# A change to a kernel

A Trainium2 kernel in Tile for eight cores. Each change is traced through the code before it is run; then its result is given, and at the end why.

## The inputs

From the reference program:

~~~python
kernel_name = 'mk_seq_preln_d1_jaxref_r8_a8cc95'
~~~

The reference program's inputs, by name, type and shape, before any split over the cores:

~~~text
L0_attn_x: bfloat16 [1, 2048, 256]
L0_attn_w_qkv: bfloat16 [384, 256]
L0_attn_w_proj: bfloat16 [256, 256]
L0_attn_q_gain: bfloat16 [16]
L0_ffn_w_router: bfloat16 [256, 8]
L0_ffn_w1: bfloat16 [8, 256, 176]
L0_ffn_w2: bfloat16 [8, 176, 256]
L0_ffn_w3: bfloat16 [8, 256, 176]
L0_ffn_ws1: bfloat16 [256, 352]
L0_ffn_ws2: bfloat16 [352, 256]
L0_ffn_ws3: bfloat16 [256, 352]
~~~

## The kernel

This version passes the check below. Parts that the changes do not touch are left out, as marked.

~~~python
import numpy as np
import ml_dtypes
import concourse.bass as bass
import concourse.tile as tile
from concourse import mybir
F32 = mybir.dt.float32
BF16 = mybir.dt.bfloat16
F16 = mybir.dt.float16
ACT = mybir.ActivationFunctionType
ALU = mybir.AluOpType
AX = mybir.AxisListType
T, D, H, KV, HD = 2048, 256, 16, 4, 16
E, F, FS = 8, 176, 352
HID = E * F + FS
NHT = 14
RMS_EPS = 1.1920929e-07
LN_EPS = 1e-5
SHIFT = 10.0
GMAX = 2.4
NEG = -30000.0
class Bank:
    def __init__(self, cls):
        self.cls, self.idx, self.left = cls, None, 0
class Direct:
    def __init__(self):
        self.turn = 0
    def op(self, eng, dur, fn, r=(), w=(), banks=(), pr=0.0, cols=0):
        for b in banks:
            if b.idx is None:
                b.idx = 3 + self.turn
                self.turn = (self.turn + 1) % 3
        fn()
class Sched:
    LAT = {"PE": 0, "DVE": 70, "ACT": 95, "POOL": 70}
    def __init__(self, nm, ns):
        self.ops, self.writer, self.readers = [], {}, {}
        self.free = {"m": list(range(nm)), "s": list(range(ns))}
        self.at, self.warm, self.first, self.guard = {}, None, 1e9, None
    def load(self, name, t):
        self.at[name] = t
    def op(self, eng, dur, fn, r=(), w=(), banks=(), pr=0.0, cols=0):
        o = dict(eng=eng, dur=dur, fn=fn, pr=(pr, len(self.ops)), deps={}, t0=0, banks=list(banks), cols=cols, end=None, attn=False, give=None)
        for x in r:
            if x in self.writer:
                o["deps"][self.writer[x]] = True
            if x in self.at:
                o["t0"] = max(o["t0"], self.at[x])
            self.readers.setdefault(x, []).append(len(self.ops))
        for x in list(w) + list(banks):
            if x in self.at:
                o["t0"] = max(o["t0"], self.at[x])
            raw = x in banks
            if x in self.writer:
                o["deps"].setdefault(self.writer[x], raw)
            for k in self.readers.get(x, ()):
                if k != len(self.ops):
                    o["deps"].setdefault(k, False)
            self.writer[x], self.readers[x] = len(self.ops), []
        for b in banks:
            b.left += 1
        self.ops.append(o)
    def run(self):
        now = {"PE": 0.0, "DVE": 0.0, "ACT": 0.0, "POOL": 0.0}
        todo = {e: [k for k, o in enumerate(self.ops) if o["eng"] == e] for e in now}
        order, ticks, release = [], {}, []
        t = 0.0
        while any(todo.values()):
            release.sort(key=lambda q: q[0])
            while release and release[0][0] <= t:
                _, b = release.pop(0)
                self.free[b.cls].append(b.idx)
            nxt = [q[0] for q in release]
            for e in now:
                if now[e] > t:
                    nxt.append(now[e])
                    continue
                best, soon = None, []
                for k in todo[e]:
                    o = self.ops[k]
                    if best is not None and self.ops[best]["pr"] <= o["pr"]:
                        continue
                    ready = o["t0"]
                    for d, raw in o["deps"].items():
                        p = self.ops[d]
                        if p["end"] is None:
                            ready = None
                            break
                        lat = (self.LAT[e] if raw else 0) if p["eng"] == e else 185
                        ready = max(ready, p["end"] + lat)
                    if ready is None:
                        continue
                    need = [b for b in o["banks"] if b.idx is None]
                    if need and not self.free[need[0].cls]:
                        rel = [q[0] for q in release if q[1].cls == need[0].cls]
                        if not rel:
                            continue
                        ready = max(ready, min(rel))
                    if ready > t:
                        nxt.append(ready)
                        soon.append((o["pr"], ready))
                        continue
# ... lines 102 to 118 left out
                for b in o["banks"]:
                    if b.idx is None:
                        b.idx = self.free[b.cls].pop(0)
                dur = o["dur"]
                if e == "PE":
                    tk = int(t // 3413)
                    dur = dur / (2.0 if ticks.get(tk - 1, 0) >= 3060 else 1.2)
                    ticks[tk] = ticks.get(tk, 0) + o["cols"]
                if o["attn"]:
                    self.first = min(self.first, t)
                o["end"] = now[e] = t + dur
                nxt.append(now[e])
                order.append((t, best))
                if o["give"]:
                    release.append((now[e] + 200, o["give"]))
                    nxt.append(now[e] + 200)
                for b in o["banks"]:
                    b.left -= 1
                    if b.left == 0:
                        release.append((now[e], b))
                        nxt.append(now[e])
            nxt = [q for q in nxt if q > t]
            assert nxt or not any(todo.values()), "scheduler stuck"
            if nxt:
                t = min(nxt)
        for _, k in sorted(order, key=lambda q: q[0]):
            if isinstance(k, tuple):
                k[0](k[1])
            else:
                if self.guard and self.ops[k]["attn"]:
                    self.guard()
                    self.guard = None
                self.ops[k]["fn"]()
        return max(o["end"] for o in self.ops)
def input_shard_spec():
    return {}
def _rope():
    inv = (np.float32(1.0) / np.float32(10000.0) ** (np.arange(0, HD, 2, dtype=np.float32) / np.float32(HD))).astype(np.float32)
    fr = np.outer(np.arange(T, dtype=np.float32), inv).astype(np.float32)
    c, s = np.cos(fr).astype(np.float32), np.sin(fr).astype(np.float32)
    return np.concatenate([c, c, s, -s], axis=1)
def kernel(tc, ins, outs):
    nc = tc.nc
# ... lines 162 to 181 left out
    blob = np.concatenate([qtab_np.reshape(8, 128, 64), ktab_np.reshape(8, 128, 64), np.ascontiguousarray(ma).view(np.float32).reshape(8, 128, 64)], axis=2)
# ... lines 183 to 189 left out
    ET = mybir.EngineType
    with ExitStack() as st:
        cst = st.enter_context(tc.tile_pool(name="cst", bufs=1))
        psp = st.enter_context(tc.tile_pool(name="psp", bufs=1, space=bass.MemoryType.PSUM))
        NS, NM = 2, 3
        ps = [psp.tile([128, 1024], F32, name=f"ps{i}") for i in range(NS)]
        pm = [psp.tile([128, 512], F32, name=f"pm{i}") for i in range(NM)]
        pm.append(psp.tile([128, 512], F32, name="pm3"))
        pm += [ps[1][:, 0:512], ps[1][:, 512:1024]]
        py = pm[3][:, 0:272].rearrange("p (h d) -> p h d", h=16)
        w_sb = cst.tile([128, 3, 256], BF16, name="w_sb")
        x_k = cst.tile([128, 2, 256], BF16, name="x_k")
        x_own = cst.tile([128, 2, 256], BF16, name="x_own")
        cids = cst.tile([128, 320], F16, name="cids")
        idh = cids[:, 0:128]
        idb = cids[:, 128:256].bitcast(BF16)
        mbs = cids[:, 256:320].rearrange("p (g j) -> p g j", g=4)
        idf = cst.tile([128, 128], F32, name="idf")
        blob = cst.tile([128, 192], F32, name="blob")
# ... lines 209 to 211 left out
        gq = cst.tile([128, 16], BF16, name="gq")
        wp_sb = cst.tile([128, 2, 256], BF16, name="wp_sb")
        wr_sb = cst.tile([128, 2, 8], BF16, name="wr_sb")
        sel_sb = cst.tile([9, NHT * 128], BF16, name="sel_sb")
        w1_sb = cst.tile([128, 2, NHT * 128], BF16, name="w1_sb")
        w3_sb = cst.tile([128, 2, NHT * 128], BF16, name="w3_sb")
        w2_sb = cst.tile([128, NHT, 256], BF16, name="w2_sb")
        wv = wqkv.rearrange("(t p) d -> p t d", p=128)
        xv = x.rearrange("(b p c) d -> c p b d", b=2, p=128, c=8)
        with tc.manual_schedule(engines={ET.SP}):
# ... lines 222 to 230 left out
        S = Sched(NM, NS)
# ... lines 232 to 234 left out
        def T(shape, dt=F32):
            uid[0] += 1
            return cst.tile(shape, dt, name=f"t{uid[0]}")
        def V(bank, shape, dt=F32):
            t = (ps if bank.cls == "s" else pm)[bank.idx]
            ap = t[:] if dt == F32 else t[:].bitcast(dt)
            n = 1
            for q in shape:
                n *= q
            ap = ap[:, 0:n]
            if len(shape) == 1:
                return ap
            names = "abcd"[:len(shape)]
            return ap.rearrange(f"p ({' '.join(names)}) -> p {' '.join(names)}", **dict(zip(names[1:], shape[1:])))
        def dve(n, fn, mode=1, **kw):
            S.op("DVE", 66 + n / (0.96 * mode), fn, **kw)
        def act(n, fn, psum=True, ptr=0, **kw):
            S.op("ACT", (50 if psum else 93) + 0.833 * n + 93 * ptr, fn, **kw)
        def pool(dur, fn, **kw):
            S.op("POOL", dur, fn, **kw)
        def pe(cols, fn, kpart=1.0, **kw):
            S.op("PE", sum(max(c, 30) for c in cols), fn, cols=sum(cols) * kpart, **kw)
        v, a, p, te = nc.vector, nc.scalar, nc.gpsimd, nc.tensor
        tt, ts, stt = v.tensor_tensor, v.tensor_scalar, v.scalar_tensor_tensor
        def table(name, w, **kw):
            S.op("ACT", 1283, lambda: a.preload_act_table_set(name), w=w, **kw)
        def rsqrt(o, n, name, pr, tab="tab6"):
            act(n, lambda: a.activation(out=o, in_=o, func=ACT.Ln), psum=False, r=[name, tab], w=[name], pr=pr)
            act(n, lambda: a.activation(out=o, in_=o, func=ACT.Exp, scale=-0.5), psum=False, r=[name, tab], w=[name], pr=pr)
        ones = T([128, 128], BF16)
        ks, vs, kts = T([128, 256], F16), T([128, 136], F16), T([128, 256], F16)
        scrap = T([1, 16], F16)
        kva, vva = T([128, 8, 256], F16), T([128, 8, 136], F16)
        qpad = [T([128, 4, 4, 32], F16) for _ in range(2)]
        QTb = [[T([128, 4, 128], F16) for _ in range(4)] for _ in range(2)]
# ... lines 270 to 272 left out
        WT = [T([128, 2, 128], BF16) for _ in range(3)]
# ... lines 274 to 282 left out
        ks4 = ks.rearrange("p (i h d) -> p i h d", i=2, h=4)
        vs4 = vs.rearrange("p (i h d) -> p i h d", i=2, h=4)
        for i, val in enumerate((1.0, 0.5, -0.5)):
            dve(1, lambda i=i, val=val: v.memset(c3[:, i:i + 1], val), w=["c3"], pr=-50)
        dve(128, lambda: v.memset(ks[:], 0.0), w=["ks"], pr=-50)
        dve(8, lambda: v.memset(ks4[:, :, :, 16:17], 1.0), w=["ks"], pr=-50)
        dve(8, lambda: v.memset(vs4[:, :, :, 16:17], 1.0), w=["vs"], pr=-50)
        for h in range(4):
            dve(256, lambda h=h: v.memset(QTb[0][h][:], 0.0), w=[f"QTb0{h}"], pr=-50)
        pool(450, lambda: p.memset(qpad[0][:], 0.0), w=["qpad0"], pr=-50)
        pool(450, lambda: p.memset(qpad[1][:], 0.0), w=["qpad1"], pr=-50)
        for b in range(2):
            pool(80, lambda b=b: p.memset(cb[b][:, 8:16], 0.5 if b == 0 else 1.0), w=[f"cb{b}"], pr=-49)
        class Ternary:
            def __init__(self, src, n, nm, tok, pr, diag_act=True, late=0):
                q2 = 2 * n
                sv = src.rearrange("p t (g k) -> p (t g) k", g=2)
                self.nm = nm
                sb, sf, s3 = T([128, q2], BF16), T([128, q2]), T([128, 3, q2])
                self.a, self.q, self.dg = T([128, q2, 128], BF16), T([128, q2, 128], BF16), T([128, q2, 128], BF16)
                dve(256 * n, lambda: v.tensor_reduce(out=sf[:], in_=sv, axis=AX.X, op=ALU.add, apply_absolute_value=True), r=[tok], w=[nm + "sf"], pr=pr)
                dve(4, lambda: ts(out=sb[:], in0=sf[:], scalar1=1.0 / 128, scalar2=1e-8, op0=ALU.mult, op1=ALU.max), r=[nm + "sf"], w=[nm + "sb"], pr=pr)
                dve(12, lambda: tt(out=s3[:], in0=sb[:, None, :].to_broadcast([128, 3, q2]), in1=c3[:, :, None].to_broadcast([128, 3, q2]), op=ALU.mult), r=[nm + "sb", "c3"], w=[nm + "s3"], pr=pr)
                for i in range(q2):
                    pi = pr + late * (i // 2)
                    S.op("DVE", 163, lambda i=i: ts(out=self.a[:, i, :], in0=sv[:, i, :], scalar1=s3[:, 1, i:i + 1], scalar2=None, op0=ALU.is_gt),
                         r=[tok, nm + "s3"], w=[f"{nm}a{i}"], pr=pi)
                    S.op("DVE", 163, lambda i=i: ts(out=self.q[:, i, :], in0=sv[:, i, :], scalar1=s3[:, 2, i:i + 1], scalar2=-1.0, op0=ALU.is_lt, op1=ALU.mult),
                         r=[tok, nm + "s3"], w=[f"{nm}q{i}"], pr=pi)
                    if diag_act:
                        S.op("ACT", 293, lambda i=i: a.mul(out=self.dg[:, i, :], in_=idb, mul=s3[:, 0, i:i + 1]), r=["cids", nm + "s3"], w=[f"{nm}d{i}"], pr=pi)
                    else:
                        pool(300, lambda i=i: p.tensor_scalar(out=self.dg[:, i, :], in0=idb, scalar1=s3[:, 0, i:i + 1], scalar2=None, op0=ALU.mult),
                             r=["cids", nm + "s3"], w=[f"{nm}d{i}"], pr=pi)
            def transpose(self, bank, u, pr):
                def f():
                    pt = V(bank, (2, 128))
                    for k in range(2):
                        te.matmul(out=pt[:, k, :], lhsT=self.a[:, 2 * u + k, :], rhs=self.dg[:, 2 * u + k, :], start=True, stop=False)
                        te.matmul(out=pt[:, k, :], lhsT=self.q[:, 2 * u + k, :], rhs=self.dg[:, 2 * u + k, :], start=False, stop=True)
                pe([128] * 4, f, r=[f"{self.nm}{x}{2 * u + k}" for x in "aqd" for k in range(2)], banks=[bank], pr=pr)
        def w_rows(tn, t, pr, u=0, cp="ACT"):
            bk = Bank("m")
            tn.transpose(bk, u, pr)
            if cp == "ACT":
                act(256, lambda: a.copy(out=WT[t][:], in_=V(bk, (2, 128))), banks=[bk], w=[f"WT{t}"], pr=pr)
            else:
                dve(256, lambda: v.tensor_copy(out=WT[t][:], in_=V(bk, (2, 128))), banks=[bk], w=[f"WT{t}"], pr=pr)
        def centred(src, tok, mv, dst, cols, nm, pr, cp, prc=None):
            bs, xc = T([128, 6]), T([128, 256], F16)
            dve(256, lambda: v.bn_stats(out=bs[:], in_=src), r=[tok], w=[nm + "bs"], pr=pr)
            dve(6, lambda: v.bn_aggr(out=mv, in_=bs[:]), r=[nm + "bs"], w=[nm + "mv"], pr=pr)
            S.op("DVE", 230, lambda: ts(out=xc[:], in0=src, scalar1=mv[:, 0:1], scalar2=None, op0=ALU.subtract), r=[tok, nm + "mv"], w=[nm + "xc"], pr=pr)
            bx = Bank("m")
            pe([128] * 2, lambda: [te.transpose(out=V(bx, (2, 128), F16)[:, k, :], in_=xc[:, 128 * k:128 * (k + 1)], identity=idh) for k in range(2)],
               r=[nm + "xc", "cids"], banks=[bx], pr=pr)
            f = lambda e_: (lambda: e_(out=dst[:, :, cols], in_=V(bx, (2, 128), F16)))
            if cp == "ACT":
                act(256, f(a.copy), banks=[bx], w=[nm + "xT"], pr=pr)
            else:
                dve(256, f(v.tensor_copy), mode=2, banks=[bx], w=[nm + "xT"], pr=pr)
        def rope_ops(eng, dst, src, tab, n, hh, nm, r, w, banks, pr, tabtok):
            ra, rb = T([128, n, hh, 16]), T([128, n, hh, 16])
            N = n * hh * 16
            cc = tab[:, :, None, 0:16].to_broadcast([128, n, hh, 16])
            s1 = tab[:, :, None, 16:24].to_broadcast([128, n, hh, 8])
            s2 = tab[:, :, None, 24:32].to_broadcast([128, n, hh, 8])
            E_ = {"DVE": v, "POOL": p}[eng]
            d = (lambda q: 66 + q / 0.96) if eng == "DVE" else (lambda q: 140 + 2.11 * q)
            S.op(eng, d(N), lambda: E_.tensor_tensor(out=ra[:], in0=src(), in1=cc, op=ALU.mult), r=r + [tabtok], w=[nm + "ra"], banks=banks, pr=pr)
            S.op(eng, d(N / 2), lambda: E_.tensor_tensor(out=rb[:, :, :, 0:8], in0=src()[:, :, :, 8:16], in1=s1, op=ALU.mult), r=r + [tabtok], w=[nm + "rb1"], banks=banks, pr=pr)
            S.op(eng, d(N / 2), lambda: E_.tensor_tensor(out=rb[:, :, :, 8:16], in0=src()[:, :, :, 0:8], in1=s2, op=ALU.mult), r=r + [tabtok], w=[nm + "rb2"], banks=banks, pr=pr)
            S.op(eng, d(N), lambda: E_.tensor_tensor(out=dst, in0=ra[:], in1=rb[:], op=ALU.add), r=[nm + "ra", nm + "rb1", nm + "rb2"], w=w, pr=pr)
        def kv_own(pr):
            nm = "k"
            mv, ev, ss = T([128, 2, 2]), T([128, 2]), T([128, 2, 5])
            for t in range(2):
                centred(x_k[:, t, :], "x_k", mv[:, t, :], xkT, slice(128 * t, 128 * t + 128), f"kb{t}", pr, ("ACT", "DVE")[t])
            bk = Bank("m")
            o = lambda: V(bk, (2, 128))
            def mm(t):
                for k in range(2):
                    te.matmul(out=o()[:, t, :], lhsT=xkT[:, k, 128 * t:128 * (t + 1)], rhs=WT[2][:, k, :], start=(t == k == 0), stop=(k == 1), skip_group_check=True)
            for t in range(2):
                pe([128] * 2, lambda t=t: mm(t), r=[f"kb{t}xT", "WT2"], banks=[bk], pr=pr)
            mvt = ["kb0mv", "kb1mv"]
            dve(2, lambda: ts(out=ev[:], in0=mv[:, :, 1], scalar1=LN_EPS, scalar2=RMS_EPS, op0=ALU.add, op1=ALU.mult), r=mvt, w=["kev"], pr=pr + 1)
            dve(2, lambda: ts(out=ss[:, :, 4], in0=mv[:, :, 1], scalar1=LN_EPS, scalar2=1.0 / 256, op0=ALU.add, op1=ALU.mult), r=mvt, w=["krs"], pr=pr + 1)
            sq, kr = T([128, 2, 64]), T([128, 2, 4, 16])
            act(128, lambda: a.activation(out=sq[:], in_=o()[:, :, 0:64], func=ACT.Square, scale=0.25), banks=[bk], w=["ksq"], pr=pr)
            rope_ops("DVE", kr[:], lambda: o()[:, :, 0:64].rearrange("p t (h d) -> p t h d", h=4), ktab, 2, 4, nm, [], ["kr"], [bk], pr, "blob")
            dve(128, lambda: v.tensor_reduce(out=ss[:, :, 0:4], in_=sq.rearrange("p t (h d) -> p t h d", h=4), axis=AX.X, op=ALU.add), r=["ksq"], w=["krs"], pr=pr)
            dve(8, lambda: tt(out=ss[:, :, 0:4], in0=ss[:, :, 0:4], in1=ev[:, :, None].to_broadcast([128, 2, 4]), op=ALU.add), r=["krs", "kev"], w=["krs"], pr=pr)
            rsqrt(ss[:], 10, "krs", pr)
            dve(128, lambda: tt(out=ks4[:, :, :, 0:16], in0=kr[:], in1=ss[:, :, 0:4, None].to_broadcast([128, 2, 4, 16]), op=ALU.mult), r=["kr", "krs"], w=["ks"], pr=pr)
            dve(128, lambda: tt(out=vs4[:, :, :, 0:16], in0=o()[:, :, 64:128].rearrange("p t (h d) -> p t h d", h=4),
                                in1=ss[:, :, 4:5, None].to_broadcast([128, 2, 4, 16]), op=ALU.mult), r=["krs"], banks=[bk], w=["vs"], pr=pr + 0.3)
            kt = Bank("m")
            pe([128] * 2, lambda: [te.transpose(out=V(kt, (2, 128), F16)[:, i, :], in_=ks[:, 128 * i:128 * (i + 1)], identity=idh) for i in range(2)],
               r=["ks", "cids"], banks=[kt], pr=pr)
            dve(256, lambda: v.tensor_copy(out=kts[:], in_=V(kt, (256,), F16)), mode=2, banks=[kt], w=["kts"], pr=pr)
            def share():
                with tc.collective(replica_groups=[list(range(8))], shared_outs=[kva[:], vva[:]], sems=2) as cc:
                    rk, rv_ = cc.sems
                    cc.remote_dma_broadcast_einops(kva[:], kts[:], remote_sem=rk, repeat="R p f -> S p R f")
                    cc.remote_dma_broadcast_einops(vva[:], vs[:], remote_sem=rv_, repeat="R p f -> S p R f")
                    cc.wait_inc(rk, 16, acquire=[kva[:]])
                    cc.wait_inc(rv_, 16, acquire=[vva[:]])
            def late_loads():
                nc.sync.dma_start(out=scrap[:], in_=kva[0:1, 0, 0:16])
                nc.sync.dma_start(out=wp_sb[:], in_=wproj.rearrange("(t p) d -> p t d", p=128))
                nc.sync.dma_start(out=wr_sb[:], in_=wr.rearrange("(k p) e -> p k e", p=128))
                nc.sync.dma_start(out=idf[:], in_=idf_d[:, :])
                nc.sync.dma_start(out=sel_sb[:], in_=sel_d[:, :])
                for wsb, we, wsh in ((w1_sb, w1, ws1), (w3_sb, w3, ws3)):
                    for k in range(2):
                        nc.sync.dma_start(out=wsb[:, k, 0:E * F].rearrange("p (e f) -> p e f", e=E),
                                          in_=we[:, 128 * k:128 * (k + 1), :].rearrange("e p f -> p e f"))
                    nc.sync.dma_start(out=wsb[:, :, E * F:HID], in_=wsh.rearrange("(k p) f -> p k f", p=128))
                nc.sync.dma_start(out=w2_sb[:, 0:11, :], in_=w2[:, :, :].flatten_outer_dims().rearrange("(t p) d -> p t d", p=128))
                nc.sync.dma_start(out=w2_sb[:, 11:13, :], in_=ws2[0:256, :].rearrange("(t p) d -> p t d", p=128))
                nc.sync.dma_start(out=w2_sb[0:96, 13, :], in_=ws2[256:352, :])
            def share_and_load():
                share()
                late_loads()
            pool(2500, share_and_load, r=["kts", "vs"], w=["kva"], pr=pr)
        qev, qmv = T([128, 2]), T([128, 2, 2])
        def q_stats(b, pr):
            centred(x_own[:, b, :], "x_own", qmv[:, b, :], xoT, slice(128 * b, 128 * b + 128), f"qb{b}", pr, ("ACT", "DVE")[b])
            dve(1, lambda: ts(out=qev[:, b:b + 1], in0=qmv[:, b, 1:2], scalar1=LN_EPS, scalar2=RMS_EPS, op0=ALU.add, op1=ALU.mult), r=[f"qb{b}mv"], w=[f"qev{b}"], pr=pr)
        def q_block(b, h0, h1, pr, early):
            nh = h1 - h0
            N = 64 * nh
            nm = f"q{b}{h0}"
            bk = Bank("m")
            def mm(u):
                t = h0 // 2 + u
                o = V(bk, (N,))[:, 128 * u:128 * (u + 1)]
                for k in range(2):
                    te.matmul(out=o, lhsT=xoT[:, k, 128 * b:128 * (b + 1)], rhs=WT[t][:, k, :], start=(u == k == 0), stop=(k == 1), skip_group_check=True)
            for u in range(N // 128):
                pe([128] * 2, lambda u=u: mm(u), r=[f"qb{b}xT", f"WT{h0 // 2 + u}"], banks=[bk], pr=pr)
            sq, ss, qr = T([128, N]), T([128, 4 * nh]), T([128, 1, 4 * nh, 16])
            act(N, lambda: a.activation(out=sq[:], in_=V(bk, (N,)), func=ACT.Square, scale=0.25), banks=[bk], w=[nm + "sq"], pr=pr)
            rope_ops("DVE", qr[:], lambda: V(bk, (1, 4 * nh, 16)), qtab[:, b:b + 1, :], 1, 4 * nh, nm, [], [nm + "qr"], [bk], pr, "blob")
            dve(N, lambda: v.tensor_reduce(out=ss[:], in_=sq.rearrange("p (h d) -> p h d", d=16), axis=AX.X, op=ALU.add), r=[nm + "sq"], w=[nm + "ss"], pr=pr)
            S.op("DVE", 80, lambda: ts(out=ss[:], in0=ss[:], scalar1=qev[:, b:b + 1], scalar2=None, op0=ALU.add), r=[nm + "ss", f"qev{b}"], w=[nm + "ss"], pr=pr)
            rsqrt(ss[:], 4 * nh, nm + "ss", pr)
            dve(4 * nh, lambda: tt(out=ss[:], in0=ss[:], in1=g4[:, 4 * h0:4 * h1], op=ALU.mult), r=[nm + "ss", "g4"], w=[nm + "ss"], pr=pr)
            dve(N, lambda: tt(out=qpad[b][:, :, h0:h1, 0:16].rearrange("p g h d -> p h g d"), in0=qr[:, 0].rearrange("p (h g) d -> p h g d", h=nh),
                              in1=ss.rearrange("p (h g) -> p h g", h=nh)[:, :, :, None].to_broadcast([128, nh, 4, 16]), op=ALU.mult),
                r=[nm + "qr", nm + "ss"], w=[f"qpad{b}"], pr=pr)
            qt = Bank("m")
            def tr():
                q_ = V(qt, (4, 128), F16)
                for g in range(4):
                    te.transpose(out=q_[:, g, :], in_=qpad[b][:, g, :, :].rearrange("p h d -> p (h d)"), identity=idh)
            pe([128] * 4, tr, r=[f"qpad{b}", "cids"], banks=[qt], pr=pr)
            for h in range(h0, h1):
                cp = lambda f, h=h: (lambda: f(out=QTb[b][h][32 * h:32 * h + 32], in_=V(qt, (4, 128), F16)[32 * h:32 * h + 32]))
                if early and h % 2 == 1:
                    act(512, cp(a.copy), banks=[qt], w=[f"QTb{b}{h}"], pr=pr)
                else:
                    dve(512, cp(v.tensor_copy), mode=2, banks=[qt], w=[f"QTb{b}{h}"], pr=pr)
        steps = [(0, t, hp) for hp in range(2) for t in range(4)] + [(0, t, None) for t in range(4, 8)]
        steps += [(1, t, hp) for t in range(12) for hp in range(2)] + [(1, t, None) for t in range(12, 16)]
        lastav = {0: [n for n, q in enumerate(steps) if q[0] == 0][-1], 1: len(steps) - 1}
        lastexp = [0]
        def attn_step(n):
            b, t, hp = steps[n]
            i = t - 8 * b
            lo = 16 * i if i >= 0 else 0
            w_ = 128 - lo
            bk = Bank("s")
            pt, ptok = (pdiag[i], f"pd{i}") if i >= 0 else (pfull[t % 3], f"pf{t % 3}")
            heads = range(4) if hp is None else range(2 * hp, 2 * hp + 2)
            f0 = 64 if hp is None else 0
            nh = len(heads)
            def sc():
                sp = V(bk, (nh, 4, 128 - f0))
                for h2, h in enumerate(heads):
                    te.matmul(out=sp[:, h2, :, lo - f0:], lhsT=kva[:, t // 2, 128 * (t % 2):128 * (t % 2) + 128], rhs=QTb[b][h][:, :, lo:128], start=True, stop=i < 0, skip_group_check=True)
                    if i >= 0:
                        te.matmul(out=sp[:, h2, :, lo - f0:lo - f0 + 16], lhsT=mas[:], rhs=mbs, start=False, stop=True, skip_group_check=True)
            pe([4 * w_] * nh + ([64] * nh if i >= 0 else []), sc, r=["kva", "shf0", "shf1", "rv"] + [f"QTb{b}{h}" for h in heads] + ["blob", "cids"], banks=[bk], pr=n)
            S.ops[-1]["attn"] = True
            ph = f"{ptok}h"
            hh0, hh1 = 4 * heads[0], 4 * heads[-1] + 4
            act(4 * nh * w_, lambda: a.activation(out=pt[:, hh0:hh1, lo:128], in_=V(bk, (4 * nh, 128 - f0))[:, :, lo - f0:], func=ACT.Exp),
                r=[ptok], w=[f"{ph}{h}" for h in heads], banks=[bk], pr=n)
            lastexp[0] = len(S.ops) - 1
            first = n == (0 if b == 0 else lastav[0] + 1)
            def av():
                for q, hh in enumerate(range(hh0, hh1)):
                    te.matmul(out=py[:, hh, :], lhsT=pt[:, hh, :], rhs=vva[:, t // 2, 68 * (t % 2) + 17 * (hh // 4):68 * (t % 2) + 17 * (hh // 4) + 17], start=(first and q == 0), stop=(t == 8 * b + 7), skip_group_check=True)
            pe([17] * (4 * nh), av, r=[f"{ph}{h}" for h in heads] + ["kva"], w=["py"], pr=n + 1.6)
            S.ops[-1]["attn"] = True
        def post(b, pr, dp, tail):
            nm = f"p{b}"
            P = lambda k: pr + dp * k
            mb_ = lambda: Bank("m")
            rden, yn, ssy, yT = T([128, 16]), T([128, 16, 16], F16), T([128, 1]), T([128, 2, 128], F16)
            S.op("DVE", 165, lambda: v.reciprocal(out=rden[:], in_=py[:, :, 16]), r=["py"], w=[nm + "rden"], pr=P(0))
            dve(256, lambda: tt(out=yn[:], in0=py[:, :, 0:16], in1=rden[:, :, None].to_broadcast([128, 16, 16]), op=ALU.mult), r=["py", nm + "rden"], w=[nm + "yn"], pr=P(0))
            if tail:
                S.ops[-1]["give"] = Bank("m")
                S.ops[-1]["give"].idx = 3
            junk = T([128, 256])
            yf = yn.rearrange("p h d -> p (h d)")
            if tail:
                act(256, lambda: a.activation(out=junk[:], in_=yf, func=ACT.Square, scale=1.0 / 16, accum_out=ssy[:]), psum=False, ptr=1, r=[nm + "yn"], w=[nm + "ssy"], pr=P(0))
            else:
                dve(320, lambda: stt(out=junk[:], in0=yf, scalar=1.0 / 256, in1=yf, op0=ALU.mult, op1=ALU.mult, accum_out=ssy[:]), r=[nm + "yn"], w=[nm + "ssy"], pr=P(0))
# ... lines 496 to 547 left out
                def cm(s0, s1, g=g, b7=b7):
                    cp = V(b7, (4, 128))
                    for s_ in range(s0, s1):
                        m = 4 * g + s_
                        te.matmul(out=cp[:, s_, :], lhsT=sel_sb[:, 128 * m:128 * (m + 1)], rhs=cT[:], start=True, stop=True)
# ... lines 553 to 564 left out
            for m2, n in enumerate(widths):
                W = n
                m0 = sum(widths[:m2])
                b8 = Bank("s" if n == 4 else "m")
                def ab_(s_, m0=m0, n=n, b8=b8):
                    ab = V(b8, (2, n, 128))
                    m = m0 + s_
                    for q, wsb in enumerate((w1_sb, w3_sb)):
                        for k in range(2):
                            te.matmul(out=ab[:, q, s_, :], lhsT=wsb[:, k, 128 * m:128 * m + 128], rhs=hT[:, k, :], start=(k == 0), stop=(k == 1))
# ... lines 575 to 578 left out
                N = 128 * n
# ... lines 580 to 594 left out
                def y2m(m0=m0, n=n):
                    for m in range(m0, m0 + n):
                        te.matmul(out=V(y2, (256,)), lhsT=hb[:, m, :], rhs=w2_sb[:, m, :], start=(m == 0), stop=(m == NHT - 1))
                pe([256] * n, y2m, r=[f"{nm}hb{m2}", "wm", "wpad"], banks=[y2], pr=prm + 0.05 if tail else P(12) + 0.1 * m2)
            dve(256, lambda: tt(out=o_sb[b][:], in0=V(y2, (256,)), in1=x1[:, b, :], op=ALU.add), r=[nm + "x1"], banks=[y2], w=[f"o{b}"], pr=P(13))
        def warm(i):
            te.matmul(out=ps[i][:, 0:128], lhsT=ones[:], rhs=ones[:], start=True, stop=True, skip_group_check=True)
        S.warm = warm
        def true_max():
            nonlocal S, WT, qpad, QTb, xoT, qev, qmv
            kept = S, WT, qpad, QTb, xoT, qev, qmv
            with tc.If(rv[0] != 0, preferred_fallthrough_block=False):
                S = Direct()
                WT = [T([128, 2, 128], BF16) for _ in range(2)]
# ... lines 609 to 626 left out
                for b in range(2):
# ... lines 628 to 631 left out
                    with tc.For_i(0, 16) as hh:
                        for ch in range(b + 1):
                            for r2 in range(2):
                                o = ps[0][:, 512 * r2:512 * r2 + 512]
                                rs = 4 * ch + 2 * r2
                                te.matmul(out=o.rearrange("p (r k) -> p r k", r=2), lhsT=QTa[b][:, bass.ds(hh, 1), :].rearrange("p o k -> p (o k)"), rhs=kva[:, rs:rs + 2, :], start=True, stop=ch != b)
                                if ch == b:
                                    te.matmul(out=o, lhsT=idh, rhs=mask[:, 512 * r2:512 * r2 + 512], start=False, stop=True)
                            v.tensor_reduce(out=rd[:, ch:ch + 1], in_=ps[0][:], axis=AX.X, op=ALU.max)
                        v.tensor_reduce(out=rm[:, bass.ds(hh, 1)], in_=rd[:, 0:b + 1], axis=AX.X, op=ALU.max)
                    ts(out=shf[:], in0=rm[:], scalar1=-1.0, scalar2=SHIFT, op0=ALU.mult, op1=ALU.add)
                    for q_ in (qpad[b], kept[2][b]):
                        v.tensor_copy(out=q_[:, :, :, 16].rearrange("p g h -> p h g"), in_=shf.rearrange("p (h g) -> p h g", h=4))
                    for g in range(4):
                        te.transpose(out=V(py_, (4, 128), F16)[:, g, :], in_=qpad[b][:, g, :, :].rearrange("p h d -> p (h d)"), identity=idh)
                    for h in range(4):
                        v.tensor_copy(out=kept[3][b][h][32 * h:32 * h + 32], in_=V(py_, (4, 128), F16)[32 * h:32 * h + 32])
            S, WT, qpad, QTb, xoT, qev, qmv = kept
        py_ = Bank("m")
        py_.idx = 3
        every = [cst.tile([128, 8, 256], BF16, name=f"every{b}") for b in range(2)]
        def gather(b):
            with tc.collective(replica_groups=[list(range(8))], shared_outs=[every[b][:]], sems=1) as cc:
                (recv,) = cc.sems
                cc.remote_dma_broadcast_einops(every[b][:], o_sb[b][:], remote_sem=recv, repeat="R p f -> S p R f")
                cc.wait_inc(recv, 16, acquire=[every[b][:]])
            nc.sync.dma_start(out=out[0].rearrange("(b p c) d -> p b (c d)", b=2, p=128, c=8)[:, b, :], in_=every[b].rearrange("p c f -> p (c f)"))
        tk = Ternary(w_sb[:, 2:3, :], 1, "tk", "w_k", -40)
        w_rows(tk, 2, -40, cp="DVE")
        tq = Ternary(w_sb[:, 0:2, :], 2, "tq", "w_q", -30, late=18)
        pool(150, lambda: p.tensor_scalar(out=g4[:], in0=gq[:], scalar1=0.25, scalar2=None, op0=ALU.mult), r=["gq"], w=["g4"], pr=-40)
        act(16, lambda: a.activation(out=gab[:], in_=gq[:], func=ACT.Abs, scale=4.0), psum=False, r=["gq"], w=["gab"], pr=-25)
        pool(150, lambda: p.tensor_scalar(out=gsh[:], in0=gab[:], scalar1=-1.0, scalar2=SHIFT, op0=ALU.mult, op1=ALU.add), r=["gab"], w=["gsh"], pr=-40)
        for b in range(2):
            pool(150, lambda b=b: p.tensor_copy(out=qpad[b][:, :, :, 16].rearrange("p g h -> p h g"), in_=gsh.rearrange("p (h g) -> p h g", h=4)),
                 r=["gsh"], w=[f"qpad{b}", f"shf{b}"], pr=-40)
        kv_own(-36)
        gmx, flg, rv = T([128, 1]), T([128, 1], mybir.dt.int32), []
        dve(16, lambda: v.tensor_reduce(out=gmx[:], in_=gq[:], axis=AX.X, op=ALU.max, apply_absolute_value=True), r=["gq"], w=["gmx"], pr=-45)
        dve(1, lambda: ts(out=flg[:], in0=gmx[:], scalar1=GMAX, scalar2=None, op0=ALU.is_gt), r=["gmx"], w=["flg"], pr=-45)
        dve(300, lambda: rv.append(nc.values_load(flg[0:1, 0:1], engines=[ET.PE, ET.Activation, ET.DVE, ET.Pool, ET.SP], min_val=0, max_val=1)), r=["flg"], w=["rv"], pr=-45)
        for i in range(1, 8):
            for u in range(2):
                pool(20 + 108 * i, lambda i=i, u=u: p.memset(pdiag[i][:, 8 * u:8 * u + 8, 0:16 * i], 0.0), r=[] if i < 4 else ["kva"], w=[f"pd{i}"], pr=-20 + i * 2)
        for h in range(4):
            pool(430, lambda h=h: p.memset(QTb[1][h][:], 0.0), r=["kva"], w=[f"QTb1{h}"], pr=2)
        pool(300, lambda: (p.memset(w1_sb[:, :, HID:], 0.0), p.memset(w3_sb[:, :, HID:], 0.0), p.memset(w2_sb[96:128, 13, :], 0.0)), r=["kva"], w=["wpad"], pr=12)
        w_rows(tq, 0, -30)
        for b in range(2):
            q_stats(b, (-26, 4)[b])
        q_block(0, 0, 2, -28, True)
        w_rows(tq, 1, -12, u=1)
        q_block(0, 2, 4, -10, True)
        q_block(1, 0, 4, 4.5, False)
        wpt = Ternary(wp_sb[:], 2, "tp", "wp", 11, diag_act=False)
        for u in range(2):
            bw = Bank("m")
            wpt.transpose(bw, u, 11)
            dve(256, lambda u=u, bw=bw: v.tensor_copy(out=WpT[:, :, 128 * u:128 * (u + 1)], in_=V(bw, (2, 128))), banks=[bw], w=["WpT"], pr=11)
        bwr = Bank("m")
        pe([32] * 2, lambda: [te.matmul(out=V(bwr, (8,)), lhsT=ones[:], rhs=wr_sb[:, k, :], start=(k == 0), stop=(k == 1)) for k in range(2)], r=["ones", "wr"], banks=[bwr], pr=12)
        for k in range(2):
            dve(8, lambda k=k: stt(out=wrc[:, k, :], in0=V(bwr, (8,)), scalar=-1.0 / 256, in1=wr_sb[:, k, :], op0=ALU.mult, op1=ALU.add), r=["wr"], banks=[bwr], w=["wrc"], pr=12)
        for n in range(lastav[0] + 1):
            attn_step(n)
        post(0, 14, 1.7, False)
        pool(300, lambda: gather(0), r=["o0"], w=["g0"], pr=40)
        for n in range(lastav[0] + 1, len(steps)):
# ... lines 700 to 703 left out
        S.guard = true_max
        with tc.manual_schedule(engines={ET.PE, ET.Activation, ET.DVE, ET.Pool, ET.SP}):
# ... lines 706 to 708 left out
~~~

## The check

Each version is built for the chip and then run in the instruction-level simulator with its race detector on. The run must end, and the outputs must be finite and agree with the reference within bounds. A version can fail by a data race, a semaphore race, a deadlock, NaN or inf, wrong values, a read of memory that it has not written, or a refusal by the build. The simulator fills memory that was never written with NaN and refuses most reads of bytes that still belong to an earlier tile. Tile gives a tile its slot at its first write; tiles of one tag take their slots in the order in which the code first writes them, while other ready work may be reordered; a deadlock over slots is found when the kernel is built.

## Change 1, to the kernel above

~~~diff
--- before.py
+++ after.py
@@ -62,7 +62,7 @@
     def run(self):
         now = {"PE": 0.0, "DVE": 0.0, "ACT": 0.0, "POOL": 0.0}
         todo = {e: [k for k, o in enumerate(self.ops) if o["eng"] == e] for e in now}
-        order, ticks, release = [], {}, []
+        order, ticks, release, held = [], {}, [], False
         t = 0.0
         while any(todo.values()):
             release.sort(key=lambda q: q[0])
@@ -70,6 +70,12 @@
                 _, b = release.pop(0)
                 self.free[b.cls].append(b.idx)
             nxt = [q[0] for q in release]
+            g = self.ops[self.guard_after]["end"]
+            if self.guard and not held and g is not None and t >= g - 1700:
+                held = True
+                order.append((t, (self.guard, None)))
+                for e in ("PE", "DVE", "ACT"):
+                    now[e] = max(now[e], t) + 750
             for e in now:
                 if now[e] > t:
                     nxt.append(now[e])
@@ -143,11 +149,8 @@
                 t = min(nxt)
         for _, k in sorted(order, key=lambda q: q[0]):
             if isinstance(k, tuple):
-                k[0](k[1])
+                k[0](*([] if k[1] is None else [k[1]]))
             else:
-                if self.guard and self.ops[k]["attn"]:
-                    self.guard()
-                    self.guard = None
                 self.ops[k]["fn"]()
         return max(o["end"] for o in self.ops)
 def input_shard_spec():
@@ -294,20 +297,28 @@
         for b in range(2):
             pool(80, lambda b=b: p.memset(cb[b][:, 8:16], 0.5 if b == 0 else 1.0), w=[f"cb{b}"], pr=-49)
         class Ternary:
-            def __init__(self, src, n, nm, tok, pr, diag_act=True, late=0):
+            def __init__(self, src, n, nm, tok, pr, diag_act=True, late=0, split=False):
                 q2 = 2 * n
                 sv = src.rearrange("p t (g k) -> p (t g) k", g=2)
                 self.nm = nm
                 sb, sf, s3 = T([128, q2], BF16), T([128, q2]), T([128, 3, q2])
                 self.a, self.q, self.dg = T([128, q2, 128], BF16), T([128, q2, 128], BF16), T([128, q2, 128], BF16)
-                dve(256 * n, lambda: v.tensor_reduce(out=sf[:], in_=sv, axis=AX.X, op=ALU.add, apply_absolute_value=True), r=[tok], w=[nm + "sf"], pr=pr)
+                if split:
+                    junk = T([128, 128], BF16)
+                    for i in range(q2):
+                        act(128, lambda i=i: a.activation(out=junk[:], in_=sv[:, i, :], func=ACT.Abs, accum_out=sf[:, i:i + 1]), psum=False, ptr=1, r=[tok], w=[nm + "sf"], pr=pr)
+                else:
+                    dve(256 * n, lambda: v.tensor_reduce(out=sf[:], in_=sv, axis=AX.X, op=ALU.add, apply_absolute_value=True), r=[tok], w=[nm + "sf"], pr=pr)
                 dve(4, lambda: ts(out=sb[:], in0=sf[:], scalar1=1.0 / 128, scalar2=1e-8, op0=ALU.mult, op1=ALU.max), r=[nm + "sf"], w=[nm + "sb"], pr=pr)
                 dve(12, lambda: tt(out=s3[:], in0=sb[:, None, :].to_broadcast([128, 3, q2]), in1=c3[:, :, None].to_broadcast([128, 3, q2]), op=ALU.mult), r=[nm + "sb", "c3"], w=[nm + "s3"], pr=pr)
                 for i in range(q2):
                     pi = pr + late * (i // 2)
-                    S.op("DVE", 163, lambda i=i: ts(out=self.a[:, i, :], in0=sv[:, i, :], scalar1=s3[:, 1, i:i + 1], scalar2=None, op0=ALU.is_gt),
+                    on_pool = split and i >= 2
+                    E_ = p.tensor_scalar if on_pool else ts
+                    eng, ed = ("POOL", 574) if on_pool else ("DVE", 163)
+                    S.op(eng, ed, lambda i=i, E_=E_: E_(out=self.a[:, i, :], in0=sv[:, i, :], scalar1=s3[:, 1, i:i + 1], scalar2=None, op0=ALU.is_gt),
                          r=[tok, nm + "s3"], w=[f"{nm}a{i}"], pr=pi)
-                    S.op("DVE", 163, lambda i=i: ts(out=self.q[:, i, :], in0=sv[:, i, :], scalar1=s3[:, 2, i:i + 1], scalar2=-1.0, op0=ALU.is_lt, op1=ALU.mult),
+                    S.op(eng, ed, lambda i=i, E_=E_: E_(out=self.q[:, i, :], in0=sv[:, i, :], scalar1=s3[:, 2, i:i + 1], scalar2=-1.0, op0=ALU.is_lt, op1=ALU.mult),
                          r=[tok, nm + "s3"], w=[f"{nm}q{i}"], pr=pi)
                     if diag_act:
                         S.op("ACT", 293, lambda i=i: a.mul(out=self.dg[:, i, :], in_=idb, mul=s3[:, 0, i:i + 1]), r=["cids", nm + "s3"], w=[f"{nm}d{i}"], pr=pi)
@@ -358,6 +369,7 @@
             mv, ev, ss = T([128, 2, 2]), T([128, 2]), T([128, 2, 5])
             for t in range(2):
                 centred(x_k[:, t, :], "x_k", mv[:, t, :], xkT, slice(128 * t, 128 * t + 128), f"kb{t}", pr, ("ACT", "DVE")[t])
+            dve(300, lambda: rv.append(nc.values_load(flg[0:1, 0:1], engines=[ET.PE, ET.Activation, ET.DVE, ET.Pool, ET.SP], min_val=0, max_val=1)), r=["flg", "WT2", "kb1xT"], w=["rv"], pr=-45)
             bk = Bank("m")
             o = lambda: V(bk, (2, 128))
             def mm(t):
@@ -375,8 +387,8 @@
             dve(8, lambda: tt(out=ss[:, :, 0:4], in0=ss[:, :, 0:4], in1=ev[:, :, None].to_broadcast([128, 2, 4]), op=ALU.add), r=["krs", "kev"], w=["krs"], pr=pr)
             rsqrt(ss[:], 10, "krs", pr)
             dve(128, lambda: tt(out=ks4[:, :, :, 0:16], in0=kr[:], in1=ss[:, :, 0:4, None].to_broadcast([128, 2, 4, 16]), op=ALU.mult), r=["kr", "krs"], w=["ks"], pr=pr)
-            dve(128, lambda: tt(out=vs4[:, :, :, 0:16], in0=o()[:, :, 64:128].rearrange("p t (h d) -> p t h d", h=4),
-                                in1=ss[:, :, 4:5, None].to_broadcast([128, 2, 4, 16]), op=ALU.mult), r=["krs"], banks=[bk], w=["vs"], pr=pr + 0.3)
+            for t in range(2):
+                act(64, lambda t=t: a.mul(out=vs4[:, t, :, 0:16], in_=o()[:, t, 64:128].rearrange("p (h d) -> p h d", h=4), mul=ss[:, t, 4:5]), ptr=1, r=["krs"], banks=[bk], w=["vs"], pr=pr + 0.3)
             kt = Bank("m")
             pe([128] * 2, lambda: [te.transpose(out=V(kt, (2, 128), F16)[:, i, :], in_=ks[:, 128 * i:128 * (i + 1)], identity=idh) for i in range(2)],
                r=["ks", "cids"], banks=[kt], pr=pr)
@@ -405,7 +417,8 @@
             def share_and_load():
                 share()
                 late_loads()
-            pool(2500, share_and_load, r=["kts", "vs"], w=["kva"], pr=pr)
+            pool(2500, share_and_load, r=["kts", "vs", "rv", "shf0", "shf1"], w=["kva"], pr=pr)
+            S.guard_after = len(S.ops) - 1
         qev, qmv = T([128, 2]), T([128, 2, 2])
         def q_stats(b, pr):
             centred(x_own[:, b, :], "x_own", qmv[:, b, :], xoT, slice(128 * b, 128 * b + 128), f"qb{b}", pr, ("ACT", "DVE")[b])
@@ -432,18 +445,19 @@
             dve(N, lambda: tt(out=qpad[b][:, :, h0:h1, 0:16].rearrange("p g h d -> p h g d"), in0=qr[:, 0].rearrange("p (h g) d -> p h g d", h=nh),
                               in1=ss.rearrange("p (h g) -> p h g", h=nh)[:, :, :, None].to_broadcast([128, nh, 4, 16]), op=ALU.mult),
                 r=[nm + "qr", nm + "ss"], w=[f"qpad{b}"], pr=pr)
-            qt = Bank("m")
-            def tr():
-                q_ = V(qt, (4, 128), F16)
-                for g in range(4):
-                    te.transpose(out=q_[:, g, :], in_=qpad[b][:, g, :, :].rearrange("p h d -> p (h d)"), identity=idh)
-            pe([128] * 4, tr, r=[f"qpad{b}", "cids"], banks=[qt], pr=pr)
-            for h in range(h0, h1):
-                cp = lambda f, h=h: (lambda: f(out=QTb[b][h][32 * h:32 * h + 32], in_=V(qt, (4, 128), F16)[32 * h:32 * h + 32]))
-                if early and h % 2 == 1:
-                    act(512, cp(a.copy), banks=[qt], w=[f"QTb{b}{h}"], pr=pr)
-                else:
-                    dve(512, cp(v.tensor_copy), mode=2, banks=[qt], w=[f"QTb{b}{h}"], pr=pr)
+            for part in ((range(h0, h1, 2), range(h0 + 1, h1, 2)) if early else (range(h0, h1),)):
+                qt = Bank("m")
+                def tr(qt=qt):
+                    q_ = V(qt, (4, 128), F16)
+                    for g in range(4):
+                        te.transpose(out=q_[:, g, :], in_=qpad[b][:, g, :, :].rearrange("p h d -> p (h d)"), identity=idh)
+                pe([128] * 4, tr, r=[f"qpad{b}", "cids"], banks=[qt], pr=pr)
+                for h in part:
+                    cp = lambda f, h=h, qt=qt: (lambda: f(out=QTb[b][h][32 * h:32 * h + 32], in_=V(qt, (4, 128), F16)[32 * h:32 * h + 32]))
+                    if early and h % 2 == 1:
+                        act(512, cp(a.copy), banks=[qt], w=[f"QTb{b}{h}"], pr=pr)
+                    else:
+                        dve(512, cp(v.tensor_copy), mode=2, banks=[qt], w=[f"QTb{b}{h}"], pr=pr)
         steps = [(0, t, hp) for hp in range(2) for t in range(4)] + [(0, t, None) for t in range(4, 8)]
         steps += [(1, t, hp) for t in range(12) for hp in range(2)] + [(1, t, None) for t in range(12, 16)]
         lastav = {0: [n for n, q in enumerate(steps) if q[0] == 0][-1], 1: len(steps) - 1}
@@ -464,7 +478,7 @@
                     te.matmul(out=sp[:, h2, :, lo - f0:], lhsT=kva[:, t // 2, 128 * (t % 2):128 * (t % 2) + 128], rhs=QTb[b][h][:, :, lo:128], start=True, stop=i < 0, skip_group_check=True)
                     if i >= 0:
                         te.matmul(out=sp[:, h2, :, lo - f0:lo - f0 + 16], lhsT=mas[:], rhs=mbs, start=False, stop=True, skip_group_check=True)
-            pe([4 * w_] * nh + ([64] * nh if i >= 0 else []), sc, r=["kva", "shf0", "shf1", "rv"] + [f"QTb{b}{h}" for h in heads] + ["blob", "cids"], banks=[bk], pr=n)
+            pe([4 * w_] * nh + ([64] * nh if i >= 0 else []), sc, r=["kva"] + [f"QTb{b}{h}" for h in heads] + ["blob", "cids"], banks=[bk], pr=n)
             S.ops[-1]["attn"] = True
             ph = f"{ptok}h"
             hh0, hh1 = 4 * heads[0], 4 * heads[-1] + 4
@@ -658,18 +672,17 @@
             nc.sync.dma_start(out=out[0].rearrange("(b p c) d -> p b (c d)", b=2, p=128, c=8)[:, b, :], in_=every[b].rearrange("p c f -> p (c f)"))
         tk = Ternary(w_sb[:, 2:3, :], 1, "tk", "w_k", -40)
         w_rows(tk, 2, -40, cp="DVE")
-        tq = Ternary(w_sb[:, 0:2, :], 2, "tq", "w_q", -30, late=18)
+        tq = Ternary(w_sb[:, 0:2, :], 2, "tq", "w_q", -31, late=18, split=True)
         pool(150, lambda: p.tensor_scalar(out=g4[:], in0=gq[:], scalar1=0.25, scalar2=None, op0=ALU.mult), r=["gq"], w=["g4"], pr=-40)
         act(16, lambda: a.activation(out=gab[:], in_=gq[:], func=ACT.Abs, scale=4.0), psum=False, r=["gq"], w=["gab"], pr=-25)
         pool(150, lambda: p.tensor_scalar(out=gsh[:], in0=gab[:], scalar1=-1.0, scalar2=SHIFT, op0=ALU.mult, op1=ALU.add), r=["gab"], w=["gsh"], pr=-40)
         for b in range(2):
             pool(150, lambda b=b: p.tensor_copy(out=qpad[b][:, :, :, 16].rearrange("p g h -> p h g"), in_=gsh.rearrange("p (h g) -> p h g", h=4)),
                  r=["gsh"], w=[f"qpad{b}", f"shf{b}"], pr=-40)
-        kv_own(-36)
         gmx, flg, rv = T([128, 1]), T([128, 1], mybir.dt.int32), []
         dve(16, lambda: v.tensor_reduce(out=gmx[:], in_=gq[:], axis=AX.X, op=ALU.max, apply_absolute_value=True), r=["gq"], w=["gmx"], pr=-45)
         dve(1, lambda: ts(out=flg[:], in0=gmx[:], scalar1=GMAX, scalar2=None, op0=ALU.is_gt), r=["gmx"], w=["flg"], pr=-45)
-        dve(300, lambda: rv.append(nc.values_load(flg[0:1, 0:1], engines=[ET.PE, ET.Activation, ET.DVE, ET.Pool, ET.SP], min_val=0, max_val=1)), r=["flg"], w=["rv"], pr=-45)
+        kv_own(-36)
         for i in range(1, 8):
             for u in range(2):
                 pool(20 + 108 * i, lambda i=i, u=u: p.memset(pdiag[i][:, 8 * u:8 * u + 8, 0:16 * i], 0.0), r=[] if i < 4 else ["kva"], w=[f"pd{i}"], pr=-20 + i * 2)
~~~

### Trace

**1. The diff by hunk.**
- `run`: adds `held`. A guard entry goes into `order` once `t >= g - 1700`, and PE, DVE and ACT are pushed on by 750.
- Emission loop: a tuple whose second item is `None` is called without arguments. The guard before the first `attn` op is gone.
- `Ternary`: with `split`, ACT computes `sf` through `accum_out` with a new `junk` [128,128] BF16, and POOL makes `a` and `q` for i >= 2.
- `kv_own`: the `rv` load moves in, with reads `flg`, `WT2`, `kb1xT`.
- `vs`: one DVE multiply becomes two ACT `mul`s.
- Share op: reads gain `rv`, `shf0`, `shf1`; `S.guard_after` is its index.
- `q_block`: early blocks use two "m" banks, each with its own transposes.
- `attn_step`: scores drop `shf0`, `shf1`, `rv`.
- Call site: `tq` gets priority -31 and `split=True`; `kv_own(-36)` moves below `flg`.

**2. Where the guard lands.** If the share op starts at t0, then `o["end"]` is t0 + 2500, so g - 1700 = t0 + 800. Before t0, `g` is `None` and the test is skipped. The guard is appended at the first visited t of at least t0 + 800. The share entry has time t0, so the sort by `q[0]` puts it first. Can an `attn` op precede the guard? Scores carry `r=["kva", ...]`, whose writer is the share op, so they start at t0 + 2500 + 185 or later. `nxt` includes POOL's own finish time t0 + 2500, so the loop visits some t in [t0 + 800, t0 + 2500] and the guard block runs at the top of that pass. The order is share, guard, attention.

**3. Loop mechanics.** Does the 750 shift stall the loop? Afterwards `now[e] > t`, so `nxt.append(now[e])` keeps time moving. `held` stops a second append. The warm-up appends are in the left-out lines, but `warm(i)` takes an integer, and `k[1] is None` is false for 0, so `warm(0)` still gets its argument. In the sort only `q[0]` is compared, so mixed entries do no harm.

**4. `rv` at the guard.** `true_max` evaluates `rv[0] != 0`. The list must be non-empty then. The share op reads token `rv`, so the load op ends, and is emitted, before t0. Is the token registered first? The load is an op inside `kv_own`, ahead of the share op. Its own reads: `flg` is written just above the moved `kv_own(-36)`, `WT2` by `w_rows(tk, 2, ...)`, and `kb1xT` by `centred` with `nm = "kb1"`. All three have writers by then. The Python names `flg` and `rv` are assigned in `kernel` before the call, and `rk, rv_` in `share` does not shadow `rv`. The old load is deleted, so only one remains.

**5. Scores without `shf0`, `shf1`, `rv`.** The dependencies now run through `kva`: share reads all three, scores read `kva`. The `qpad` column-16 copies carry `w=[..., f"shf{b}"]` and are created before `kv_own`, so share sees their writers. They are emitted ahead of the guard, so they cannot overwrite a shift that `true_max` puts into `kept[2][b]`. The chain `gq`, `gab`, `gsh`, `shf` needs nothing from share, so no cycle forms.

**6. An earlier guard against query work in flight.** May a transpose be emitted before the guard and its QTb copy after it? Yes, the 750 hold does not exclude that. If the branch is not taken, nothing happens. If taken, the late copy restores rows with the ordinary shift. That shift is one number per query and head, multiplied by the ones column in `ks4[:, :, :, 16:17]`, so it cancels in the division by `py[:, :, 16]` unless an exponential leaves its range. For a block transposed after the guard, `kept[2][b]` already holds the new column. Whether the drawn gains exceed `GMAX = 2.4` is not printed.

**7. Guard reads.** Visible reads in `true_max` are `kva`, `idh`, the masks and its own tiles, besides `rv[0]`. Would it use the second half of `tq`, whose POOL ops may follow the guard? `true_max` makes a fresh `WT` and saves the kept one; the lines that fill it are left out, so no finding rests on them. Its PSUM is `ps[0]`, `pm[3]`, `pm[4]`, `pm[5]`, the last two being halves of `ps[1]`. `Sched` hands "m" indices 0 to 2 until `give`, and "s" banks only to ops after `kva` among the printed lines. No live bank is hit.

**8. Could the If hang?** The remote send and the wait on POOL are emitted before the branch, so reaching the branch needs nothing issued behind it. Other engines may wait at it for `kva`, which depends only on every core's earlier share. That closes the cycle question.

**9. `split` in `Ternary`.** For `tq`, q2 = 4. Each i writes `sf[:, i:i+1]`, i = 0 to 3, so every column has a writer. All four carry token `tqsf`; write-after-write chains them, and `sb` depends on the last. `accum_out=sf` is FP32, and `post` has the same FP32 form on the unfilled tile `ssy`, so it sets rather than adds to the old value. The Trainium skill's activation-table page says the accumulator sums the fp32 results along the free dimension, so the BF16 `junk` does not round the sum. `Abs` is filler in every table set by the ScalarE page. Sum order may move the last fp32 bits, which seldom survives rounding to BF16.

**10. POOL compares.** For i = 2 and 3, `p.tensor_scalar` reads SBUF BF16 with an FP32 [128,1] scalar and writes SBUF BF16. No PSUM operand appears. The diagonal branch already has the call form with a pointer scalar; `is_gt`, `is_lt` and the second op beside a pointer scalar are new, and the Trainium skill does not list POOL's compare ops. Lambda defaults bind `i` and `E_`. Tokens `tqa2`, `tqq2` and so on keep their names, so `transpose` with u=1 waits on them across engines.

**11. `vs` on ACT.** For t = 0 and 1, input is PSUM [128,4,16] at columns 64 to 127, output `vs4[:, t, :, 0:16]` in SBUF F16, scale `ss[:, t, 4:5]` FP32. ACT may read PSUM. Token `krs` covers column 4 after `rsqrt`. Both ops list `bk`, so the bank stays taken until both end, and share waits on the second `vs` writer, which follows the first. Column 16 keeps the earlier memset.

**12. Split transposes.** For `q_block(0, 0, 2)` the parts are {0} and {1}; for (2, 4) they are {2} and {3}. Non-early gives `range(0, 4)` as before. `tr(qt=qt)` and `cp(..., qt=qt)` bind the right bank. Each early part holds one bank from its transposes until its only copy, and that copy needs no further bank, so these parts cannot lock up the three "m" banks. A later `qpad0` writer waits for both transposes by the reader list. Once both of its matmul ops have run, `kv_own`'s `bk` is likewise released without acquiring another bank.

**13. Weighing.** SBUF growth is one 256-byte `junk`, so space is not in question. No printed line gives a certain failure. The riskiest new placement is the branch ahead of unfinished query work, closed for its inputs by `r=["kts", "vs", "rv", "shf0", "shf1"]` and for the scores by `r=["kva"]`. What remains is the left-out part of `true_max` and the POOL compares. The forecast is that the version passes.

Verdict before the run: it passes the check (chance of passing: 81 in 100).

### Result

The version passed the check.

## Why change 1 passed

A near version read memory that it had not written, or went out of bounds:

~~~text
concourse.bass_interp.WorkerFailure: Worker process crashed during simulation: 1 (exit code 1), 2 (exit code 1), 3 (exit code 1), 4 (exit code 1), 5 (exit code 1), 6 (exit code 1), 7 (exit code 1), 8 (exit code 1)
Worker 1 raised RuntimeError: Attempt to read data for sbuf tensor t72_206 (id: 92) accessed memory that's uninitialized
(The other workers' errors are in this exception's `raised`, and on stderr.)
~~~

From that version to this one:

~~~diff
--- before.py
+++ after.py
@@ -680,8 +680,8 @@
             pool(150, lambda b=b: p.tensor_copy(out=qpad[b][:, :, :, 16].rearrange("p g h -> p h g"), in_=gsh.rearrange("p (h g) -> p h g", h=4)),
                  r=["gsh"], w=[f"qpad{b}", f"shf{b}"], pr=-40)
-        kv_own(-36)
         gmx, flg, rv = T([128, 1]), T([128, 1], mybir.dt.int32), []
         dve(16, lambda: v.tensor_reduce(out=gmx[:], in_=gq[:], axis=AX.X, op=ALU.max, apply_absolute_value=True), r=["gq"], w=["gmx"], pr=-45)
         dve(1, lambda: ts(out=flg[:], in0=gmx[:], scalar1=GMAX, scalar2=None, op0=ALU.is_gt), r=["gmx"], w=["flg"], pr=-45)
+        kv_own(-36)
         for i in range(1, 8):
             for u in range(2):
~~~

The easiest place to break was the flag load that the change moves into `kv_own`. It reads token `flg`, and `Sched.op` knows only writers already registered: `if x in self.writer: o["deps"][self.writer[x]] = True`. So the call to `kv_own(-36)` must stand after the op with `w=["flg"]`. In this version it does: the `tensor_reduce` into `gmx` and the `is_gt` into `flg` come first, and the load depends on the latter.

In the near version the call stood above them. The load then got no dependency for `flg`, and was entered as a reader. When the `is_gt` op was registered, `for k in self.readers.get(x, ())` made it wait for the load. The order was thus reversed on every schedule, and `nc.values_load(flg[0:1, 0:1], ...)` read unwritten bytes. The message names `t72_206`. Left-out lines keep that number from being recounted, but the two versions differ only in the place of `kv_own(-36)`, and `flg` is the one token read inside it whose writer the move passes. The lambda's late binding of `flg` and `rv` raised no Python error, because both names exist by emission. This rule comes from the code; the refusal comes from the message.

The earlier guard holds because share now reads `rv`, `shf0` and `shf1`, and scores still read `kva`.

The trace in hindsight. Step 4 decided it: it asks whether the token is registered first and closes on `flg` "written just above the moved `kv_own(-36)`". It did not say that the opposite order would reverse the dependency, and step 13 ranked the branch as riskier.

Step 8 is false in "the wait on POOL" if that means `cc.wait_inc`: here, on slots from `cc.sems` and without `block_collective=True`, it executes nothing and holds no engine. This core's later accesses to `kva` or `vva` wait for the count, which depends only on every core's earlier share, so the conclusion stands.

Steps 3, 7 and 13 leaned on left-out lines. The pass settles, for the drawn inputs in the simulator, the POOL compares, the ACT sums and the split transposes. Step 6's late copy under a taken branch stays open, since the drawn gains are not printed; not run separately on the chip.

To carry over. When a read moves to an earlier registration point in a scheduler that derives dependencies from registration order, check that its token's writer is registered first; otherwise the scheduler here orders the writer after the reader.
